# A change to a kernel

A Trainium2 kernel in raw Bass. Each change is traced through the code before it is run; then its result is given, and at the end why.

## The inputs

From the reference program:

~~~python
kernel_name = 'mk_gnn_resnorm_d2_gnn_r64_92fd05'
~~~

The reference program's inputs, by name, type and shape:

~~~text
x: float32 [100000, 64]
src: int32 [50000]
dst: int32 [50000]
edge_weight: float32 [50000]
L0_gnn_W1: float32 [64, 64]
L0_gnn_W2: float32 [64, 64]
L0_gnn_b1: float32 [1, 64]
L0_gnn_b2: float32 [1, 64]
L1_gnn_W1p: float32 [64, 64]
L1_gnn_b1p: float32 [64]
L1_gnn_W2p: float32 [64, 64]
L1_gnn_b2p: float32 [64]
L1_gnn_W1u: float32 [128, 64]
L1_gnn_b1u: float32 [64]
L1_gnn_W2u: float32 [64, 64]
L1_gnn_b2u: float32 [64]
~~~

## The kernel

This version passes the check below.

~~~python
import numpy as np
import concourse.bass as bass
from concourse import mybir
from contextlib import ExitStack
F32 = mybir.dt.float32
BF16 = mybir.dt.bfloat16
I32 = mybir.dt.int32
ALU = mybir.AluOpType
ACT = mybir.ActivationFunctionType
AX_X = mybir.AxisListType.X
P = 128
D = 64
WT = 4
WE = WT * P
G = 8
CR = P * G
FW = G * D
GH = G // 2
L2_EPS = 1e-12
LN_EPS = 1e-5
SLOPE = 0.2
AHEAD = 16
class Turns:
    def __init__(self, eng, per, j=None, counts=(), laps=()):
        self.eng, self.per, self.j = eng, per, j
        if j is not None:
            self.count = {k: eng.snap(j * per + (k + 1)) for k in counts}
            self.lap = {(n, times): eng.snap(j * times + n * times) for n, times in laps}
    def wait(self, sem, k):
        if self.j is not None:
            self.eng.wait_ge(sem, self.count[k])
        elif k >= 0:
            self.eng.wait_ge(sem, k + 1)
    def wait_slot(self, sems, k, times, since=0):
        n = (k - since) // self.per + 1
        if self.j is not None:
            self.eng.wait_ge(sems[k % self.per], self.lap[n, times])
        elif n > 0:
            self.eng.wait_ge(sems[k % self.per], n * times)
    def at(self, k, size):
        return k * size if self.j is None else self.eng.snap(self.j * (self.per * size) + k * size)
def run_turns(eng, per, first, start, turns, last, body, counts=(), laps=()):
    for k in range(first, start):
        body(Turns(eng, per), k)
    with eng.Fori(0, turns) as j:
        t = Turns(eng, per, j, counts, laps)
        for k in range(start, start + per):
            body(t, k)
    for k in range(start + turns * per, last + 1):
        body(Turns(eng, per), k)
def gnn_kernel(nc, x, src, dst, edge_weight, w1a, w2a, b1a, b2a, w1p, b1p, w2p, b2p, w1u, b1u, w2u, b2u, out):
    N = x.shape[0]
    E = src.shape[0]
    EC = E // P
    ER = E - EC * P
    NWIN = 2 * -(-E // (2 * WE))
    TILES = NWIN * WT
    assert TILES > EC
    NCH = -(-N // CR)
    TAIL = N - (NCH - 1) * CR
    TG = next(g for g in range(G, 0, -1) if TAIL % g == 0 and TAIL // g <= P)
    TP = TAIL // TG
    TRASH = N + 1
    AROWS = P * -(-(TRASH + WE) // P)
    EXTRA = next(p for p in range(P, 0, -1) if (AROWS - N) % p == 0)
    ZC = AROWS // P * D
    ZPARTS = next(z for z in range(20, 200) if ZC % z == 0)
    x1 = nc.dram_tensor("x1", (N, D), F32, kind="Internal").ap()
    agg = [nc.dram_tensor(f"agg{n}", (AROWS, D), F32, kind="Internal").ap() for n in range(2)]
    ctx = ExitStack()
    with ctx:
        def sb(name, shape, dt=F32, c=ctx):
            return c.enter_context(nc.sbuf_tensor(name, shape, dt))
        def pb(name, c):
            return c.enter_context(nc.psum_tensor(name, [P, 512], F32))
        def sem(name, c=ctx):
            return c.enter_context(nc.semaphore(name))
        gather_idx = [sb(f"gather_idx{n}", [P, TILES], I32) for n in range(2)]
        scatter_raw = [sb(f"scatter_raw{n}", [P, TILES], I32) for n in range(2)]
        ew = sb("ew", [P, TILES])
        sw = [sb(f"sw{n}", [P, NWIN, 2 * WT]) for n in range(2)]
        ident = sb("ident", [P, P])
        earlier = sb("earlier", [P, P])
        earlier_b = sb("earlier_b", [P, P], BF16)
        trash_i = sb("trash_i", [P, WT], I32)
        trash = sb("trash", [P, WT])
        ones3 = sb("ones3", [P, P], BF16)
        wz = sb("wz", [P, 3 * D])
        wp1 = sb("wp1", [P, P])
        wp2 = sb("wp2", [P, P])
        wu1 = sb("wu1", [P, D])
        wu2 = sb("wu2", [P, P])
        bp1 = sb("bp1", [P, 1])
        bu1 = sb("bu1", [P, 1])
        NB0, NB1, NB2 = 2 * 3 * D, WT * D, G * D
        NB = NB0 + NB1 + NB2
        brow = sb("brow", [1, NB])
        brest = sb("brest", [1, NB])
        bparts = sb("bparts", [1, 3, NB], BF16)
        bias = sb("bias", [P, NB], BF16)
        bias0, bias1, bias2 = bias[:, 0:NB0], bias[:, NB0:NB0 + NB1], bias[:, NB0 + NB1:NB]
        zeros = sb("zeros", [P, max(ZC // ZPARTS, FW)])
        loaded = sem("loaded")
        prepared = sem("prepared")
        made = sem("made")
        weights_in = sem("weights_in")
        chain = sem("chain")
        split_done = sem("split_done")
        zeroed = [sem(f"zeroed{n}") for n in range(2)]
        zeros_made = sem("zeros_made")
        table_loads, weight_loads = [], []
        for t, s in ((gather_idx[0], src), (scatter_raw[0], dst), (ew, edge_weight), (gather_idx[1], dst), (scatter_raw[1], src)):
            table_loads.append((t[:, 0:EC], s[0:EC * P].rearrange("(p t) -> p t", p=P)))
            if ER:
                table_loads.append((t[0:ER, EC:EC + 1], s[EC * P:E].rearrange("(p t) -> p t", t=1)))
        for t, w in ((wp1, w1p), (wp2, w2p), (wu2, w2u)):
            weight_loads += [(t[0:D, 0:D], w), (t[D:2 * D, D:2 * D], w)]
        weight_loads += [(wz[0:D, 0:D], w1a), (wz[D:2 * D, D:2 * D], w2a),
                         (wz[0:D, 2 * D:3 * D], w1a), (wz[D:2 * D, 2 * D:3 * D], w2a), (wu1[:, :], w1u)]
        for t, b in ((bp1, b1p), (bu1, b1u)):
            for h in range(2):
                weight_loads.append((t[h * D:(h + 1) * D, 0:1], b.rearrange("(f o) -> f o", o=1)))
        for h in range(2):
            weight_loads += [(brow[0:1, (3 * h) * D:(3 * h + 1) * D], b1a), (brow[0:1, (3 * h + 1) * D:(3 * h + 2) * D], b2a)]
        for at, times, b in ((NB0, WT, b2p), (NB0 + NB1, G, b2u)):
            for g in range(times):
                weight_loads.append((brow[0:1, at + g * D:at + (g + 1) * D], b.rearrange("(o f) -> o f", o=1)))
        N_TABLES, N_WEIGHTS = 16 * len(table_loads), 16 * len(weight_loads)
        with nc.Block() as block:
            @block.vector
            def _(dve):
                dve.memset(zeros[:, :], 0.0).then_inc(zeros_made, 1)
                for t, pad in ((gather_idx[0], 0), (gather_idx[1], 0), (scatter_raw[0], N), (scatter_raw[1], N)):
                    dve.memset(t[:, EC:TILES], pad)
                dve.memset(ew[:, EC:TILES], 0.0).then_inc(prepared, 1)
                dve.memset(ones3[:, :], 0.0).then_inc(prepared, 1)
                dve.wait_ge(prepared, 2)
                dve.memset(ones3[0:3, :], 1.0)
                dve.wait_ge(made, 4)
                dve.tensor_copy(trash[:, :], trash_i[:, :])
                dve.tensor_copy(earlier_b[:, :], earlier[:, :])
                dve.wait_ge(loaded, N_TABLES)
                for n in range(2):
                    dve.tensor_copy(sw[n][:, :, 0:WT], scatter_raw[n][:, :].rearrange("p (k b) -> p k b", b=WT))
                    dve.tensor_copy(sw[n][:, :, WT:2 * WT], ew[:, :].rearrange("p (k b) -> p k b", b=WT))
            @block.gpsimd
            def _(pool):
                pool.memset(ident[:, :], 0.0).then_inc(made, 1)
                pool.memset(earlier[:, :], 1.0).then_inc(made, 1)
                pool.wait_ge(made, 2)
                pool.affine_select(out=ident[:, :], in_=ident[:, :], compare_op=ALU.not_equal, fill=1.0, base=0,
                                   pattern=[[-1, P]], channel_multiplier=1)
                pool.affine_select(out=earlier[:, :], in_=earlier[:, :], compare_op=ALU.is_gt, fill=0.0, base=0,
                                   pattern=[[-1, P]], channel_multiplier=1).then_inc(made, 1)
                pool.iota(trash_i[:, :], pattern=[[P, WT]], base=TRASH, channel_multiplier=1).then_inc(made, 1)
            @block.sync
            def _(sp):
                sp.wait_ge(prepared, 1)
                for to, of in table_loads:
                    sp.dma_start(to, of).then_inc(loaded, 16)
                sp.wait_ge(loaded, N_TABLES)
        def edge_phase(n, table_in, table_out):
            c = ExitStack()
            with c:
                idx = [sb(f"idx{n}_{s}", [P, WT], I32, c) for s in range(2)]
                win = [sb(f"win{n}_{s}", [P, 2 * WT], F32, c) for s in range(2)]
                xg = [sb(f"xg{n}_{s}", [P, WT, D], F32, c) for s in range(2)]
                PRE = min(AHEAD, NWIN - 4) if n == 0 else 0
                if PRE:
                    xg_pre = sb("xg_pre", [P, PRE, WT, D], F32, c)
                    gathered_pre = [sem(f"gathered_pre{q}") for q in range(-(-PRE // 4))]
                START = PRE + 2 if PRE else 4
                m = sb(f"m{n}", [P, WT, D], F32, c)
                part = [[sb(f"part{n}_{q}_{s}", [P, WT, D + 2], BF16, c) for q in range(3)] for s in range(2)]
                rows = [sb(f"rows{n}_{s}", [P, WE], F32, c) for s in range(2)]
                eq = [sb(f"eq{n}_{s}", [P, WT * (WE + P)], BF16, c) for s in range(2)]
                ms = [sb(f"ms{n}_{s}", [P, WT, D], F32, c) for s in range(2)]
                before = [sb(f"before{n}_{s}", [P, WT], F32, c) for s in range(2)]
                shift = [sb(f"shift{n}_{s}", [P, WT], F32, c) for s in range(2)]
                sidx = [sb(f"sidx{n}_{s}", [P, WT], I32, c) for s in range(2)]
                masked = sb(f"masked{n}", [P, WT, P], BF16, c)
                rowp = [pb(f"rowp{n}_{s}", c) for s in range(2)]
                sums = [pb(f"sums{n}_{s}", c) for s in range(2)]
                if n == 1:
                    nt_s = [sb(f"nt_s{s}", [P, 2, P], F32, c) for s in range(2)]
                    g1 = [sb(f"g1_{s}", [P, 2, P], F32, c) for s in range(2)]
                    g2 = [sb(f"g2_{s}", [P, WT, D], F32, c) for s in range(2)]
                    ffn = [pb(f"ffn{s}", c) for s in range(2)]
                    ffo = [pb(f"ffo{s}", c) for s in range(2)]
                idx_in = [sem(f"idx_in{n}_{s}") for s in range(2)]
                win_in = [sem(f"win_in{n}_{s}") for s in range(2)]
                gathered = [sem(f"gathered{n}_{s}") for s in range(2)]
                scattered = [sem(f"scattered{n}_{s}") for s in range(2)]
                rows_up = sem(f"rows_up{n}")
                rows_in = sem(f"rows_in{n}")
                compared = sem(f"compared{n}")
                counted = sem(f"counted{n}")
                messaged = sem(f"messaged{n}")
                summed = sem(f"summed{n}")
                copied = sem(f"copied{n}")
                indexed = sem(f"indexed{n}")
                shifted, masked_in, totalled, gated, multiplied, rest1, part0, part1 = (sem(f"{q}{n}") for q in (
                    "shifted", "masked_in", "totalled", "gated", "multiplied", "rest1_", "part0_", "part1_"))
                preset = sem(f"preset{n}")
                passed = sem(f"passed{n}")
                if n == 1:
                    turned = sem("turned")
                    turned_in = sem("turned_in")
                    mixed = sem("mixed")
                    gelu1 = sem("gelu1")
                    mixed2 = sem("mixed2")
                    gelu2 = sem("gelu2")
                with nc.Block() as block:
                    @block.sync
                    def _(sp):
                        def body(t, k):
                            s = k % 2
                            at = t.at(k, 1)
                            if k >= PRE:
                                at4 = t.at(k, WT)
                                t.wait_slot(gathered, k - 2, 16 * WT, PRE)
                                sp.dma_start(idx[s][:, :], gather_idx[n][:, bass.ds(at4, WT)]).then_inc(idx_in[s], 16)
                            t.wait(indexed, k - 2)
                            sp.dma_start(win[s][:, :], sw[n][:, bass.ds(at, 1), :].rearrange("p o b -> p (o b)")
                                         ).then_inc(win_in[s], 16)
                        for k in range(2):
                            body(Turns(sp, 2), k)
                        if n == 0:
                            sp.wait_ge(zeros_made, 1)
                            cleared = agg[0].rearrange("(p r) f -> p (r f)", p=P)
                            for z in range(ZPARTS):
                                cut = slice(z * ZC // ZPARTS, (z + 1) * ZC // ZPARTS)
                                sp.dma_start(cleared[:, cut], zeros[:, 0:ZC // ZPARTS]).then_inc(zeroed[0], 16)
                        run_turns(sp, 2, 2, START, (NWIN - START) // 2, NWIN - 1, body, range(START - 2, START),
                                  (((START - PRE) // 2, 16 * WT),))
                        if n == 0:
                            sp.wait_ge(prepared, 3)
                            for to, of in weight_loads:
                                sp.dma_start(to, of).then_inc(weights_in, 16)
                            sp.wait_ge(split_done, 1)
                            for r in range(3):
                                sp.dma_start(bias[r:r + 1, :], bparts[0:1, r, :]).then_inc(weights_in, 16)
                            sp.wait_ge(weights_in, N_WEIGHTS + 48)
                    @block.gpsimd
                    def _(pool):
                        def body(t, k):
                            s = k % 2
                            if PRE <= k < NWIN or t.j is not None:
                                t.wait_slot(idx_in, k, 16, PRE)
                                t.wait(multiplied if n == 0 else turned, k - 2)
                                pool.sem_inc(passed, 1)
                                for b in range(WT):
                                    pool.indirect_dma_start(
                                        out=xg[s][:, b, :], out_offset=None, in_=table_in[:, :],
                                        in_offset=bass.IndirectOffsetOnAxis(ap=idx[s][:, b:b + 1], axis=0),
                                    ).then_inc(gathered[s], 16)
                            if k >= 2:
                                if k == 2 and n == 0 and t.j is None:
                                    pool.wait_ge(zeroed[0], 16 * ZPARTS)
                                t.wait(copied, k - 2)
                                t.wait(indexed, k - 2)
                                t.wait_slot(scattered, k - 3, 16 * WT)
                                pool.sem_inc(passed, 1)
                                for b in range(WT):
                                    pool.indirect_dma_start(
                                        out=table_out[:, :],
                                        out_offset=bass.IndirectOffsetOnAxis(ap=sidx[s][:, b:b + 1], axis=0),
                                        in_=ms[s][:, b, :], in_offset=None, compute_op=ALU.add,
                                    ).then_inc(scattered[s], 16)
                        for k in range(PRE):
                            for b in range(WT):
                                at = k * WT + b
                                pool.indirect_dma_start(
                                    out=xg_pre[:, k, b, :], out_offset=None, in_=table_in[:, :],
                                    in_offset=bass.IndirectOffsetOnAxis(ap=gather_idx[n][:, at:at + 1], axis=0),
                                ).then_inc(gathered_pre[k // 4], 16)
                        run_turns(pool, 2, 2 if PRE else 0, START, (NWIN - START) // 2, NWIN + 1, body,
                                  range(START - 2, START),
                                  (((START - PRE) // 2 + 1, 16), (START // 2 - 1, 16 * WT), (START // 2, 16 * WT)))
                        for s in range(2):
                            pool.wait_ge(scattered[s], 16 * WT * (NWIN // 2))
                    @block.tensor
                    def _(pe):
                        def spread_rows(t, k):
                            t.wait_slot(win_in, k, 16)
                            t.wait(rows_in, k - 2)
                            for b in range(WT):
                                last = pe.transpose(rowp[k % 2][:, b * P:(b + 1) * P],
                                                    win[k % 2][:, b:b + 1].to_broadcast([P, P]), ident[:, :])
                            last.then_inc(rows_up, 1)
                        def transpose_neighbours(t, k):
                            s = k % 2
                            t.wait_slot(gathered, k, 16 * WT)
                            t.wait(gelu1, k - 2)
                            for q in range(2):
                                last = pe.transpose(ffn[s][:, q * P:(q + 1) * P],
                                                    xg[s][:, 2 * q:2 * q + 2, :].rearrange("p a f -> p (a f)"), ident[:, :])
                            last.then_inc(turned, 1)
                        def first_product(t, k):
                            s = k % 2
                            t.wait(turned_in, k)
                            pe.matmul(ffn[s][:, 256:512], wp1[:, :], nt_s[s][:, :, :].rearrange("p a f -> p (a f)"),
                                      start=True, stop=True).then_inc(mixed, 1)
                        def second_product(t, k):
                            s = k % 2
                            t.wait(gelu1, k)
                            t.wait(gelu2, k - 2)
                            pe.matmul(ffo[s][:, 0:WT * D], ones3[:, :], bias1, start=True, stop=False)
                            for q in range(2):
                                last = pe.matmul(ffo[s][:, q * P:(q + 1) * P], g1[s][:, q, :], wp2[:, :],
                                                 start=False, stop=(q == 1))
                            last.then_inc(mixed2, 1)
                        def add_equal(t, k):
                            s = k % 2
                            t.wait(compared, k)
                            t.wait(messaged, k)
                            t.wait(copied, k - 2)
                            t.wait(indexed, k - 2)
                            for a in range(WT):
                                for b in range(WT):
                                    same = eq[s][:, b * WE + a * P:b * WE + (a + 1) * P]
                                    for q in range(3):
                                        w = D + 1 if b < a and q == 0 else D
                                        last = pe.matmul(sums[s][:, a * (D + 1):a * (D + 1) + w], same,
                                                         part[s][q][:, b, 0:w], start=(b == q == 0),
                                                         stop=(b == WT - 1 and q == 2))
                            last.then_inc(summed, 1)
                        def body(t, k):
                            here, last = t.j is not None or k < NWIN, t.j is not None or k > 0
                            if here and n == 1:
                                transpose_neighbours(t, k)
                            if here:
                                spread_rows(t, k)
                            if here and n == 1:
                                first_product(t, k)
                            if last:
                                add_equal(t, k - 1)
                            if here and n == 1:
                                second_product(t, k)
                        run_turns(pe, 2, 0, START, (NWIN - START) // 2, NWIN, body, range(START - 3, START + 2),
                                  ((START // 2 + 1, 16), (START // 2 + 1, 16 * WT)))
                    @block.scalar
                    def _(act):
                        if n == 1:
                            act.activation(g1[0][:, 0, 0:1], ident[:, 0:1], ACT.Gelu).then_inc(preset, 1)
                            act.wait_ge(preset, 1)
                        def rows_to_sbuf(t, k):
                            t.wait(rows_up, k)
                            t.wait(compared, k - 2)
                            act.activation(rows[k % 2][:, :], rowp[k % 2][:, :], ACT.Copy).then_inc(rows_in, 1)
                        def neighbours_to_sbuf(t, k):
                            s = k % 2
                            t.wait(turned, k)
                            act.activation(nt_s[s][:, :, :].rearrange("p a f -> p (a f)"), ffn[s][:, 0:256],
                                           ACT.Copy).then_inc(turned_in, 1)
                        def first_gelu(t, k):
                            s = k % 2
                            t.wait(mixed, k)
                            act.activation(g1[s][:, :, :].rearrange("p a f -> p (a f)"), ffn[s][:, 256:512],
                                           ACT.Gelu, bias=bp1[:, 0:1]).then_inc(gelu1, 1)
                        def second_gelu(t, k):
                            s = k % 2
                            t.wait(mixed2, k)
                            t.wait(multiplied, k - 2)
                            act.activation(g2[s][:, :, :].rearrange("p a f -> p (a f)"), ffo[s][:, 0:WT * D],
                                           ACT.Gelu).then_inc(gelu2, 1)
                        def sums_to_sbuf(t, k):
                            t.wait(totalled, k)
                            t.wait_slot(scattered, k - 2, 16 * WT)
                            act.activation(ms[k % 2][:, :, :],
                                           sums[k % 2][:, 0:WT * (D + 1)].rearrange("p (a f) -> p a f", a=WT)[:, :, 0:D],
                                           ACT.Copy).then_inc(copied, 1)
                        def body(t, k):
                            here, last = t.j is not None or k < NWIN, t.j is not None or k > 0
                            if here and n == 1:
                                neighbours_to_sbuf(t, k)
                            if here:
                                rows_to_sbuf(t, k)
                            if here and n == 1:
                                first_gelu(t, k)
                            if last:
                                sums_to_sbuf(t, k - 1)
                            if here and n == 1:
                                second_gelu(t, k)
                        run_turns(act, 2, 0, START, (NWIN - START) // 2, NWIN, body, range(START - 3, START + 2),
                                  ((START // 2 - 1, 16 * WT), (START // 2, 16 * WT)))
                    @block.vector
                    def _(dve):
                        for s in range(2):
                            dve.memset(part[s][0][:, :, D:D + 2], 1.0)
                        if n == 0:
                            for t in (wp1, wp2, wu2, wz):
                                dve.memset(t[:, :], 0.0)
                            dve.memset(bias[:, :], 0.0).then_inc(prepared, 1)
                        def prepare_weights():
                            dve.wait_ge(weights_in, N_WEIGHTS)
                            dve.tensor_scalar(wz[:, 2 * D:3 * D], wz[:, 2 * D:3 * D], SLOPE, None, ALU.mult)
                            b0 = brow[0:1, 0:NB0].rearrange("o (h k f) -> o h k f", h=2, k=3)
                            step = 0
                            def link(ins):
                                nonlocal step
                                step += 1
                                ins.then_inc(chain, 1)
                                dve.wait_ge(chain, step)
                            link(dve.tensor_tensor(b0[:, :, 2, :], b0[:, :, 0, :], b0[:, :, 1, :], ALU.add))
                            link(dve.tensor_scalar(b0[:, :, 2, :], b0[:, :, 2, :], SLOPE, None, ALU.mult))
                            link(dve.tensor_copy(bparts[0:1, 0, :], brow[0:1, :]))
                            link(dve.tensor_tensor(brest[0:1, :], brow[0:1, :], bparts[0:1, 0, :], ALU.subtract))
                            link(dve.tensor_copy(bparts[0:1, 1, :], brest[0:1, :]))
                            link(dve.tensor_tensor(brest[0:1, :], brest[0:1, :], bparts[0:1, 1, :], ALU.subtract))
                            dve.tensor_copy(bparts[0:1, 2, :], brest[0:1, :]).then_inc(split_done, 1)
                        def compare(t, k):
                            s = k % 2
                            t.wait(rows_in, k)
                            t.wait_slot(win_in, k, 16)
                            t.wait(summed, k - 2)
                            for b in range(WT):
                                last = dve.tensor_scalar(eq[s][:, b * WE:(b + 1) * WE], rows[s][:, :], win[s][:, b:b + 1], None,
                                                         ALU.is_equal)
                            last.then_inc(compared, 1)
                            t.wait(indexed, k - 2)
                            dve.tensor_tensor(shift[s][:, :], win[s][:, 0:WT], trash[:, :], ALU.subtract).then_inc(shifted, 1)
                            t.wait(compared, k)
                            t.wait(counted, k - 1)
                            own = eq[s][:, :].rearrange("p (b e) -> p b e", b=WT)[:, :, 0:P]
                            lower = earlier_b[:, :].rearrange("p (o e) -> p o e", o=1).to_broadcast([P, WT, P])
                            dve.tensor_tensor(masked[:, :, :], own, lower, ALU.mult).then_inc(masked_in, 1)
                            t.wait(masked_in, k)
                            dve.tensor_reduce(before[s][:, :], masked[:, :, :], AX_X, ALU.add).then_inc(counted, 1)
                        def message(t, k):
                            s = k % 2
                            if n == 0:
                                if k < PRE:
                                    dve.wait_ge(gathered_pre[k // 4], 16 * WT * min(4, PRE - k // 4 * 4))
                                    of = xg_pre[:, k, :, :]
                                else:
                                    t.wait_slot(gathered, k, 16 * WT, PRE)
                                    of = xg[s][:, :, :]
                            else:
                                t.wait(gelu2, k)
                                of = g2[s][:, :, :]
                            t.wait_slot(win_in, k, 16)
                            t.wait(messaged, k - 1)
                            wb = win[s][:, WT:2 * WT].rearrange("p (b o) -> p b o", o=1).to_broadcast([P, WT, D])
                            dve.tensor_tensor(m[:, :, :], of, wb, ALU.mult).then_inc(multiplied, 1)
                            cut = [part[s][q][:, :, 0:D] for q in range(3)]
                            t.wait(multiplied, k)
                            t.wait(summed, k - 2)
                            dve.tensor_copy(cut[0], m[:, :, :]).then_inc(part0, 1)
                            t.wait(part0, k)
                            dve.tensor_tensor(m[:, :, :], m[:, :, :], cut[0], ALU.subtract).then_inc(rest1, 1)
                            t.wait(rest1, k)
                            dve.tensor_copy(cut[1], m[:, :, :]).then_inc(part1, 1)
                            t.wait(part1, k)
                            dve.tensor_tensor(cut[2], m[:, :, :], cut[1], ALU.subtract).then_inc(messaged, 1)
                        def index(t, k):
                            s = k % 2
                            t.wait(summed, k)
                            t.wait(counted, k)
                            got = sums[s][:, 0:WT * (D + 1)].rearrange("p (a f) -> p a f", a=WT)[:, 1:WT, D]
                            dve.tensor_tensor(before[s][:, 1:WT], before[s][:, 1:WT], got, ALU.add).then_inc(totalled, 1)
                            t.wait(totalled, k)
                            t.wait(shifted, k)
                            dve.scalar_tensor_tensor(out=shift[s][:, :], in0=before[s][:, :], scalar=0.0, in1=shift[s][:, :],
                                                     op0=ALU.is_equal, op1=ALU.mult).then_inc(gated, 1)
                            t.wait(gated, k)
                            t.wait_slot(scattered, k - 2, 16 * WT)
                            dve.tensor_tensor(sidx[s][:, :], shift[s][:, :], trash[:, :], ALU.add).then_inc(indexed, 1)
                        def body(t, k):
                            here, last = t.j is not None or k < NWIN, t.j is not None or k > 0
                            if here and n == 0:
                                message(t, k)
                            if here:
                                compare(t, k)
                            if last:
                                index(t, k - 1)
                            if here and n == 1:
                                message(t, k)
                        run_turns(dve, 2, 0, START, (NWIN - START) // 2, NWIN, body, range(START - 3, START + 2),
                                  ((START // 2 - 1, 16 * WT), (START // 2, 16 * WT), (START // 2 + 1, 16 * WT),
                                   (START // 2 + 1, 16), ((START - PRE) // 2 + 1, 16 * WT)))
                        if n == 0:
                            prepare_weights()
        def dense_phase(n):
            x_in, table_out = (x, x1) if n == 0 else (x1, out)
            c = ExitStack()
            with c:
                S = 6
                GF = 2 + n
                sums_of = agg[n][0:N, :]
                pair = [sb(f"pair{n}_{s}", [P, G, 2, D], F32, c) for s in range(S)]
                xs = [sb(f"xs{n}_{s}", [P, G, D], F32, c)[:, :, :] if n == 0 else pair[s][:, :, 0, :] for s in range(S)]
                y = [sb(f"y{n}_{s}", [P, G, D], F32, c) for s in range(S)]
                small = {q: [sb(f"{q}{n}_{s}", [P, G], F32, c) for s in range(S)]
                         for q in ("ssq", "inv", "mean", "var", "rstd")}
                mhalf = sb(f"mhalf{n}", [P, G], F32, c)
                sq_a, sq_b = (sb(f"sq_{q}{n}", [P, G, D], F32, c) for q in "ab")
                turned_s = [[sb(f"turned_s{n}_{s}_{h}", [P, GH * P], F32, c) for h in range(2)] for s in range(2)]
                turned_p = [pb(f"turned_p{n}_{h}", c) for h in range(2)]
                if n == 0:
                    relu = [sb(f"relu_{h}", [P, GH, 2 * D], F32, c) for h in range(2)]
                    zp = [c.enter_context(nc.psum_tensor(f"zp{h}", [P, GH, 256], F32)) for h in range(2)]
                else:
                    hid_s = [sb(f"hid_s{s}", [P, GH * P], F32, c) for s in range(2)]
                    hid_p = [pb(f"hid_p{s}", c) for s in range(2)]
                    out_p = [pb(f"out_p{s}", c) for s in range(2)]
                loads = [sem(f"loads{n}_{s}") for s in range(S)]
                stores = [sem(f"stores{n}_{s}") for s in range(S)]
                mhalf_in = sem(f"mhalf_in{n}")
                passed = sem(f"passed_d{n}")
                two = lambda name: [sem(f"{name}{n}_{h}") for h in range(2)]
                turned = two("turned_d")
                turned_in = two("turned_in_d")
                (squared, ssq_in, ssq_ready, inv_ready, scaled, added, added_dve, mean_in, centred, squared2, var_in, var_ready,
                 rstd_ready, normed) = (sem(f"{q}{n}") for q in (
                     "squared", "ssq_in", "ssq_ready", "inv_ready", "scaled", "added", "added_dve", "mean_in", "centred", "squared2",
                     "var_in", "var_ready", "rstd_ready", "normed"))
                if n == 0:
                    product = sem("product")
                    z_up, relu_in, half_added, y_half = two("z_up"), two("relu_in"), two("half_added"), two("y_half")
                    y_made = y_half[1]
                else:
                    hid_up = two("hid_up")
                    hid_in = sem("hid_in")
                    out_up = sem("out_up")
                    y_made = sem("y_made")
                START = S + 1
                TURNS = (NCH - START - 4) // S
                def run_steps(eng, steps, counts, laps):
                    def body(t, k):
                        for what, behind in steps:
                            if t.j is not None or 0 <= k - behind < NCH:
                                what(t, k - behind)
                    run_turns(eng, S, min(b for _, b in steps), START, TURNS, NCH - 1 + max(b for _, b in steps), body,
                              counts, laps)
                def wide(t):
                    return t[:, :].rearrange("p (g o) -> p g o", o=1).to_broadcast([P, G, D])
                def flat(t):
                    return t.rearrange("p g f -> p (g f)")
                with nc.Block() as block:
                    @block.sync
                    def _(sp):
                        def rows_of(table, t, k):
                            at = t.at(k, CR)
                            if t.j is None and k == NCH - 1:
                                return table[at:at + TAIL, :].rearrange("(p g) f -> p g f", g=TG), TP, TG
                            return table[bass.ds(at, CR), :].rearrange("(p g) f -> p g f", g=G), P, G
                        def load(t, k):
                            s = k % S
                            xr, p, g = rows_of(x_in, t, k)
                            ar, p, g = rows_of(sums_of, t, k)
                            t.wait(added, k - S)
                            t.wait(added_dve, k - S)
                            for h in range(2):
                                t.wait(turned[h], k - S)
                            sp.dma_start(xs[s][0:p, 0:g, :], xr).then_inc(loads[s], 16)
                            sp.dma_start(pair[s][0:p, 0:g, 1, :], ar).then_inc(loads[s], 16)
                        def store(t, k):
                            s = k % S
                            to, p, g = rows_of(table_out, t, k)
                            t.wait(normed, k)
                            sp.dma_start(to, y[s][0:p, 0:g, :]).then_inc(stores[s], 16)
                        def clear(t, k):
                            to, p, g = rows_of(agg[1], t, k)
                            sp.dma_start(to, zeros[0:p, 0:g * D].rearrange("p (g f) -> p g f", g=g)).then_inc(zeroed[1], 16)
                        if n == 0:
                            sp.dma_start(agg[1][N:AROWS, :].rearrange("(p r) f -> p (r f)", p=EXTRA),
                                         zeros[0:EXTRA, 0:(AROWS - N) // EXTRA * D]).then_inc(zeroed[1], 16)
                        run_steps(sp, ((load, -3), (store, 5)) + (((clear, 0),) if n == 0 else ()), range(START - 5, START + S + 3 - S), ())
                        for s in range(S):
                            sp.wait_ge(stores[s], 16 * len(range(s, NCH, S)))
                        if n == 0:
                            sp.wait_ge(zeroed[1], 16 * (NCH + 1))
                    @block.gpsimd
                    def _(pool):
                        pool.memset(mhalf[:, :], -0.5).then_inc(mhalf_in, 1)
                        pool.wait_ge(mhalf_in, 1)
                        def add(t, k):
                            s = k % S
                            t.wait(scaled, k)
                            pool.tensor_tensor(y[s][:, GF:G, :], y[s][:, GF:G, :], xs[s][:, GF:G, :], ALU.add).then_inc(added, 1)
                        def multiply(t, k):
                            s = k % S
                            t.wait_slot(loads, k, 32)
                            for h in range(2):
                                t.wait(turned[h], k - S)
                            pool.tensor_tensor(pair[s][:, :, 0, :], xs[s], pair[s][:, :, 1, :], ALU.mult
                                               ).then_inc(product, 1)
                        def inverse_norm(t, k):
                            t.wait(ssq_ready, k)
                            pool.tensor_tensor(small["inv"][k % S][:, :], small["ssq"][k % S][:, :], mhalf[:, :], ALU.pow
                                               ).then_inc(inv_ready, 1)
                        def inverse_deviation(t, k):
                            t.wait(var_ready, k)
                            pool.tensor_tensor(small["rstd"][k % S][:, :], small["var"][k % S][:, :], mhalf[:, :], ALU.pow
                                               ).then_inc(rstd_ready, 1)
                        if n == 0:
                            run_steps(pool, ((add, 3), (inverse_norm, 2), (multiply, -2), (inverse_deviation, 4)),
                                      range(START - 4, START + S), ((2, 32), (3, 32)))
                        else:
                            run_steps(pool, ((inverse_norm, 2), (inverse_deviation, 4), (add, 2)),
                                      range(START - 4, START + S - 2), ())
                    @block.tensor
                    def _(pe):
                        def transpose_half(h):
                            def step(t, k):
                                s = k % S
                                if n == 0:
                                    t.wait(product, k)
                                else:
                                    t.wait_slot(loads, k, 32)
                                t.wait(turned_in[h], k - 1)
                                for g in range(GH):
                                    last = pe.transpose(turned_p[h][:, g * P:(g + 1) * P], pair[s][:, h * GH + g, :, :].rearrange("p a f -> p (a f)"),
                                                        ident[:, :])
                                last.then_inc(turned[h], 1)
                            return step
                        def products_half(h):
                            def step(t, k):
                                t.wait(turned_in[h], k)
                                t.wait(half_added[h], k - 1)
                                for g in range(0, GH, 2):
                                    pe.matmul(zp[h][:, g:g + 2, 0:3 * D], ones3[:, :],
                                              bias0.rearrange("p (g f) -> p g f", g=2), start=True, stop=False)
                                    for e in range(2):
                                        last = pe.matmul(zp[h][:, g + e, 0:3 * D],
                                                         turned_s[k % 2][h][:, (g + e) * P:(g + e + 1) * P], wz[:, :],
                                                         start=False, stop=(e == 1))
                                last.then_inc(z_up[h], 1)
                            return step
                        def hidden_half(h):
                            def step(t, k):
                                t.wait(turned_in[h], k)
                                t.wait(hid_in, k - 2)
                                pe.matmul(hid_p[k % 2][h * D:(h + 1) * D, :], wu1[:, :], turned_s[k % 2][h][:, :],
                                          start=True, stop=True).then_inc(hid_up[h], 1)
                            return step
                        def outputs(t, k):
                            t.wait(hid_in, k)
                            t.wait(y_made, k - 2)
                            pe.matmul(out_p[k % 2][:, :], ones3[:, :], bias2, start=True, stop=False)
                            to = out_p[k % 2][:, :].rearrange("p (h g f) -> p h g f", h=2, g=GH)
                            for g in range(GH):
                                last = pe.matmul(to[:, :, g, :], hid_s[k % 2][:, g * P:(g + 1) * P], wu2[:, :],
                                                 start=False, stop=(g == GH - 1))
                            last.then_inc(out_up, 1)
                        if n == 0:
                            run_steps(pe, ((products_half(0), 0), (transpose_half(1), -2), (transpose_half(0), -1),
                                           (products_half(1), -1)), range(START - 1, START + S + 2), ())
                        else:
                            run_steps(pe, ((hidden_half(0), 0), (transpose_half(0), -1), (transpose_half(1), -2),
                                           (outputs, 0), (hidden_half(1), -1)),
                                      range(START - 2, START + S + 1), ((2, 32), (3, 32)))
                    @block.scalar
                    def _(act):
                        if n == 1:
                            act.activation(hid_s[0][:, 0:1], ident[:, 0:1], ACT.Gelu).then_inc(passed, 1)
                            act.wait_ge(passed, 1)
                        def turned_to_sbuf(h):
                            def step(t, k):
                                t.wait(turned[h], k)
                                t.wait(z_up[h] if n == 0 else hid_up[h], k - 2)
                                act.activation(turned_s[k % 2][h][:, :], turned_p[h][:, :], ACT.Copy).then_inc(turned_in[h], 1)
                            return step
                        def relus(h):
                            def step(t, k):
                                t.wait(z_up[h], k)
                                t.wait(y_half[h], k - 1)
                                act.activation(relu[h][:, :, :], zp[h][:, :, 0:2 * D], ACT.Relu, scale=1.0 - SLOPE
                                               ).then_inc(relu_in[h], 1)
                            return step
                        def gelu_hidden(t, k):
                            for h in range(2):
                                t.wait(hid_up[h], k)
                            t.wait(out_up, k - 2)
                            act.activation(hid_s[k % 2][:, :], hid_p[k % 2][:, :], ACT.Gelu, bias=bu1[:, 0:1]
                                           ).then_inc(hid_in, 1)
                        def gelu_out(t, k):
                            t.wait(out_up, k)
                            t.wait_slot(stores, k - S, 16)
                            act.activation(flat(y[k % S][:, :, :]), out_p[k % 2][:, :], ACT.Gelu).then_inc(y_made, 1)
                        def square(t, k):
                            if n == 0:
                                t.wait(y_half[0], k)
                            t.wait(y_made, k)
                            t.wait(ssq_in, k - 1)
                            act.activation(sq_a[:, :, :], y[k % S][:, :, :], ACT.Square).then_inc(squared, 1)
                        def square_centred(t, k):
                            t.wait(centred, k)
                            t.wait(var_in, k - 1)
                            act.activation(sq_b[:, :, :], y[k % S][:, :, :], ACT.Square, scale=D ** -0.5
                                           ).then_inc(squared2, 1)
                        if n == 0:
                            run_steps(act, ((square, 2), (relus(1), 1), (square_centred, 4), (relus(0), 1),
                                            (turned_to_sbuf(0), 0), (turned_to_sbuf(1), -1)),
                                      range(START - 5, START + S + 1), ())
                        else:
                            run_steps(act, ((gelu_hidden, 1), (turned_to_sbuf(0), 0), (square_centred, 4),
                                            (turned_to_sbuf(1), -1), (gelu_out, 1), (square, 1)),
                                      range(START - 5, START + S + 1), ((1, 16),))
                    @block.vector
                    def _(dve):
                        def halves(h):
                            return slice(h * GH, (h + 1) * GH)
                        def first_add(h):
                            def step(t, k):
                                t.wait(relu_in[h], k)
                                t.wait_slot(stores, k - S, 16)
                                dve.tensor_tensor(y[k % S][:, halves(h), :], relu[h][:, :, 0:D], zp[h][:, :, 2 * D:3 * D], ALU.add
                                                  ).then_inc(half_added[h], 1)
                            return step
                        def second_add(h):
                            def step(t, k):
                                yh = y[k % S][:, halves(h), :]
                                t.wait(half_added[h], k)
                                dve.tensor_tensor(yh, yh, relu[h][:, :, D:2 * D], ALU.add).then_inc(y_half[h], 1)
                            return step
                        def sum_squares(t, k):
                            t.wait(squared, k)
                            dve.tensor_reduce(small["ssq"][k % S][:, :], sq_a[:, :, :], AX_X, ALU.add).then_inc(ssq_in, 1)
                        def guard_squares(t, k):
                            ssq = small["ssq"][k % S]
                            t.wait(ssq_in, k)
                            dve.tensor_scalar(ssq[:, :], ssq[:, :], L2_EPS, None, ALU.max).then_inc(ssq_ready, 1)
                        def scale(t, k):
                            s = k % S
                            t.wait(inv_ready, k)
                            dve.tensor_tensor(y[s][:, GF:G, :], y[s][:, GF:G, :],
                                              small["inv"][s][:, GF:G].rearrange("p (g o) -> p g o", o=1).to_broadcast([P, G - GF, D]),
                                              ALU.mult).then_inc(scaled, 1)
                            for g in range(GF):
                                last = dve.scalar_tensor_tensor(out=y[s][:, g, :], in0=y[s][:, g, :], scalar=small["inv"][s][:, g:g + 1],
                                                                in1=xs[s][:, g, :], op0=ALU.mult, op1=ALU.add)
                            last.then_inc(added_dve, 1)
                        def mean(t, k):
                            s = k % S
                            t.wait(added, k)
                            t.wait(added_dve, k)
                            dve.tensor_reduce(small["mean"][s][:, :], y[s][:, :, :], AX_X, ALU.add).then_inc(mean_in, 1)
                        def centre(t, k):
                            s = k % S
                            t.wait(mean_in, k)
                            dve.scalar_tensor_tensor(out=y[s][:, :, :], in0=wide(small["mean"][s]), scalar=-1.0 / D,
                                                     in1=y[s][:, :, :], op0=ALU.mult, op1=ALU.add).then_inc(centred, 1)
                        def variance(t, k):
                            t.wait(squared2, k)
                            dve.tensor_reduce(small["var"][k % S][:, :], sq_b[:, :, :], AX_X, ALU.add).then_inc(var_in, 1)
                        def guard_variance(t, k):
                            var = small["var"][k % S]
                            t.wait(var_in, k)
                            dve.tensor_scalar(var[:, :], var[:, :], LN_EPS, None, ALU.add).then_inc(var_ready, 1)
                        def normalize(t, k):
                            s = k % S
                            t.wait(rstd_ready, k)
                            dve.tensor_tensor(y[s][:, :, :], y[s][:, :, :], wide(small["rstd"][s]), ALU.mult
                                              ).then_inc(normed, 1)
                        if n == 0:
                            run_steps(dve, ((second_add(1), 1), (scale, 2), (sum_squares, 1), (normalize, 5), (first_add(1), 0),
                                            (guard_squares, 1), (variance, 3), (mean, 2), (guard_variance, 3),
                                            (first_add(0), 0), (centre, 2), (second_add(0), 0)),
                                      range(START - 5, START + S), ((1, 16), (2, 16)))
                        else:
                            run_steps(dve, ((centre, 3), (scale, 2), (guard_squares, 1), (normalize, 5), (variance, 3),
                                            (mean, 2), (guard_variance, 3), (sum_squares, 0)),
                                      range(START - 5, START + S), ())
        edge_phase(0, x, agg[0])
        dense_phase(0)
        edge_phase(1, x1, agg[1])
        dense_phase(1)
_INS = ['x', 'src', 'dst', 'edge_weight', 'L0_gnn_W1', 'L0_gnn_W2', 'L0_gnn_b1', 'L0_gnn_b2', 'L1_gnn_W1p', 'L1_gnn_b1p',
        'L1_gnn_W2p', 'L1_gnn_b2p', 'L1_gnn_W1u', 'L1_gnn_b1u', 'L1_gnn_W2u', 'L1_gnn_b2u']
def kernel(**inputs):
    import numpy as _np
    import concourse.bacc as _bacc
    from concourse import mybir as _mybir
    from concourse.bass_utils import run_bass_kernel_spmd as _run
    nc = _bacc.Bacc("TRN2", target_bir_lowering=False, num_devices=1)
    arrays, args = {}, []
    for name in _INS:
        a = _np.ascontiguousarray(inputs[name])
        arrays[f"in_{name}"] = a
        args.append(nc.dram_tensor(f"in_{name}", a.shape, _mybir.dt.from_np(a.dtype), kind="ExternalInput").ap())
    args.append(nc.dram_tensor("out_0", arrays["in_x"].shape, _mybir.dt.float32, kind="ExternalOutput").ap())
    gnn_kernel(nc, *args)
    r = _run(nc, [arrays], core_ids=[0])
    return r.results[0]["out_0"]
~~~

## The check

Each version is built for the chip and then run in the instruction-level simulator with its race detector on. The run must end, and the outputs must be finite and agree with the reference within bounds. A version can fail by a data race, a semaphore race, a deadlock, NaN or inf, wrong values, a read of memory that it has not written, or a refusal by the build. The simulator fills memory that was never written with NaN and refuses most reads of bytes that still belong to an earlier tile.

## Change 1, to the kernel above

~~~diff
--- before.py
+++ after.py
@@ -230,6 +230,8 @@
                             cleared = agg[0].rearrange("(p r) f -> p (r f)", p=P)
                             for z in range(ZPARTS):
                                 cut = slice(z * ZC // ZPARTS, (z + 1) * ZC // ZPARTS)
+                                if z >= 2:
+                                    sp.wait_ge(zeroed[0], 16 * (z - 1))
                                 sp.dma_start(cleared[:, cut], zeros[:, 0:ZC // ZPARTS]).then_inc(zeroed[0], 16)
                         run_turns(sp, 2, 2, START, (NWIN - START) // 2, NWIN - 1, body, range(START - 2, START),
                                   (((START - PRE) // 2, 16 * WT),))
~~~

### Trace

1. The diff has one hunk, in `edge_phase`, sync engine, under `if n == 0`. Inside `for z in range(ZPARTS)` it adds `if z >= 2: sp.wait_ge(zeroed[0], 16 * (z - 1))` before each clearing DMA. It touches the semaphore `zeroed[0]`, the DRAM table `agg[0]` (via `cleared`) and the SBUF source `zeros`. No shape, slot, PSUM bank or tile is altered, and no wait is removed.

2. How many trips meet the new wait? `ZPARTS = next(z for z in range(20, 200) if ZC % z == 0)` is at least 20, so z = 2 to ZPARTS-1 all do, at least 18 waits. The branch is Python, unrolled at build time.

3. Can the new wait hang? Before the wait at z, the queue has issued DMAs 0 to z-1, whose full sum is 16z. The wait asks for 16(z-1), one DMA less. At z = 2 that is 16 with 32 coming; at z = 10, 144 with 160 coming; at z = 19, 288 with 304 coming. The DMAs themselves depend only on `zeros`, made under `sp.wait_ge(zeros_made, 1)`. Nothing from Pool is needed, so every wait is eventually met. No deadlock arises here.

4. Is the end count still right? Pool has `pool.wait_ge(zeroed[0], 16 * ZPARTS)` before its first scatter. The DMA count is still ZPARTS and each adds 16, so that wait still needs every increment. The scatter-add remains ordered after all clears.

5. Are data accesses affected? The pieces `cut` are disjoint column ranges of `cleared`, and `zeros` is only read here. A throttle adds delay before the following `run_turns` on sync, and `idx`/`win` loads of later windows keep their own waits. No new data race follows.

6. Which increments can meet the new wait? At z = 2, DMAs 0 and 1 have both been issued with nothing between them, and both add 16 to `zeroed[0]`. The wait is for 16. Does DMA 0 have to be the one that supplies it? Both come from sync, which is HWDGE. The Trainium skill's page on DMA says completion is not FIFO per issuing engine, and that when two DMAs in flight share one semaphore, a wait for the earlier one's total can pass on the later one's partial increments. So 16 can be made of DMA 0 alone, DMA 1 alone, or some of each, for instance 10 and 6.

7. A middle trip, z = 10: the wait is for 144. The previous wait, at z = 9, was for 128 with DMAs 0 to 8 issued, so one DMA's worth was still outstanding, and DMA 9 has since been added. Up to 16 increments may be missing, and they may belong to DMA 8, DMA 9, or even an older one such as DMA 7, since the earlier wait did not pin down which had finished. The last trip, z = ZPARTS-1, has the same form.

8. Could something else order the two DMAs? Between the issue of z-1 and that of z-2, the only instruction is the preceding wait, for 16(z-2), which was evaluated with z-1 DMAs outstanding and does not require DMA z-2. Nothing closes the question: the wait is ambiguous on each trip.

9. Do other waits of this kernel have the same form? `loaded`, `zeroed[1]` and the Pool wait on `zeroed[0]` ask for the whole sum of what has been issued. `win_in` and `idx_in` are split into two slots, and a slot is reissued only after `indexed` or `gathered` of k-2, so one load per slot is outstanding. `gathered_pre` is one semaphore per group of four windows, awaited in full: 16·4·4 = 256 for a full group. `weights_in` at N_WEIGHTS comes before the three bias DMAs, which wait on `split_done`. Each of these has a single set of increments that can meet it; the new wait is different.

10. Does the ambiguity corrupt a value? The wait guards only issue of the next clear, whose bytes are disjoint, so the numbers would come out right on any schedule. The check also counts semaphore races as failures, however, and this one exists on each schedule of the unrolled code.

11. Weighing: no hang, no data race, no wrong values. The one fault is the wait at z = 2 and after, with two DMAs in flight on one semaphore and a threshold below their full sum. The forecast is that the race detector reports a semaphore race on `zeroed[0]`, first at z = 2.

Verdict before the run: it fails with a semaphore race (chance of passing: 9 in 100).

### Result

The version failed with a semaphore race.

~~~text
SemaphoreRace: SP (I-116) waits for semaphore $106 zeroed0 >= 16, which can be met by SP (I-113) (incremented it to 16) and also by SP (I-114) (incremented it to 32): on hardware the wait may pass after either.
~~~

## Trying a fix

Step 6 found it: at z = 2 the SP wait for `zeroed0` >= 16 (I-116) can be met by clear 0 (I-113) or clear 1 (I-114). Each clear in flight needs its own semaphore, and Pool's final wait must cover both.

~~~diff
--- before.py
+++ after.py
@@ -107,5 +107,5 @@
         chain = sem("chain")
         split_done = sem("split_done")
-        zeroed = [sem(f"zeroed{n}") for n in range(2)]
+        zeroed = [sem(f"zeroed{n}") for n in range(3)]
         zeros_made = sem("zeros_made")
         table_loads, weight_loads = [], []
@@ -232,6 +232,6 @@
                                 cut = slice(z * ZC // ZPARTS, (z + 1) * ZC // ZPARTS)
                                 if z >= 2:
-                                    sp.wait_ge(zeroed[0], 16 * (z - 1))
-                                sp.dma_start(cleared[:, cut], zeros[:, 0:ZC // ZPARTS]).then_inc(zeroed[0], 16)
+                                    sp.wait_ge(zeroed[z % 2 * 2], 16 * (z // 2))
+                                sp.dma_start(cleared[:, cut], zeros[:, 0:ZC // ZPARTS]).then_inc(zeroed[z % 2 * 2], 16)
                         run_turns(sp, 2, 2, START, (NWIN - START) // 2, NWIN - 1, body, range(START - 2, START),
                                   (((START - PRE) // 2, 16 * WT),))
@@ -259,5 +259,6 @@
                             if k >= 2:
                                 if k == 2 and n == 0 and t.j is None:
-                                    pool.wait_ge(zeroed[0], 16 * ZPARTS)
+                                    pool.wait_ge(zeroed[0], 16 * ((ZPARTS + 1) // 2))
+                                    pool.wait_ge(zeroed[2], 16 * (ZPARTS // 2))
                                 t.wait(copied, k - 2)
                                 t.wait(indexed, k - 2)
~~~

At clear z its parity's semaphore has been given exactly z // 2 increments of 16, so the wait takes the full sum and pins clear z-2; two clears still overlap. Pool's two counts add up to ZPARTS for odd or even ZPARTS, keeping the scatters behind every clear. `zeroed[1]` remains with `agg[1]`. One more semaphore is held throughout, a small risk. No other fault is expected. Chance of passing: 95 in 100.

The patched version passed the check.

The run confirms that one semaphore per parity removes the race, and that Pool's two waits raise no new fault; it was not run on a chip. The patch cures the fault: before clear z, clear z-2 is known to have landed, while z-1 may still be in flight, so the throttle of two stays. It gives up one more semaphore and adds one more wait on Pool. The printed code shows no other place to mend.

## Why change 1 failed

The deciding rule is in the message: a wait must not be one that different increments can meet. The Trainium skill's DMA page supports it: completion is not FIFO per issuing engine, and when two DMAs in flight share one semaphore, a wait for the earlier one's total can pass on the later one's partial increments. Before the change no wait stood between the clears; Pool's `16 * ZPARTS` took every increment. On a chip only the throttle would be inexact (not run).

The trace in hindsight. The trace's forecast was right, and steps 6 and 10 decided it. Step 8 is false for z = 2: "the only instruction is the preceding wait". At z = 1 the condition `if z >= 2` gives no wait, so nothing stands between DMAs 0 and 1; from z = 3 it holds, with "outstanding" read as issued, since the earlier waits let at most two DMAs' worth of increments be missing. The conclusion stands. The result bears out step 10's statement that the check counts this race as a failure; its claim that no value changes is read from the code, since the failing run ended at the race. The patched version passed with the throttle kept.

To carry over. When a wait is added to throttle DMAs on one semaphore, compare its threshold with the sum of all increments that are not ordered after it: if it is smaller, each increment left out must be ordered after the ones that the wait counts, or the wait does not say which DMA finished.
